# A change to a kernel

A Trainium2 kernel in Tile. Each change is traced through the code before it is run; then its result is given, and at the end why.

## The inputs

From the reference program:

~~~python
kernel_name = 'mk_flamingo_gated_d1_seqx_r4_21e41c'
~~~

The reference program's inputs, by name, type and shape:

~~~text
x: float32 [8, 256, 512]
ctx_2048: float32 [8, 256, 512]
g_xattn: float32 [1]
g_ffn: float32 [1]
L0_ffn_norm_w: float32 [512]
L0_ffn_gate_w: float32 [16, 512]
L0_ffn_gate_b: float32 [16]
L0_ffn_w1: float32 [16, 1024, 512]
L0_ffn_b1: float32 [16, 1024]
L0_ffn_w2: float32 [16, 512, 512]
L0_ffn_b2: float32 [16, 512]
~~~

## The kernel

This version passes the check below. Parts that the changes do not touch are left out, as marked.

~~~python
from contextlib import ExitStack
import concourse.bass as bass
import concourse.tile as tile
from concourse import mybir
from concourse.bass import ts
from concourse.masks import make_identity
from concourse._compat import with_exitstack
F32 = mybir.dt.float32
I32 = mybir.dt.int32
U32 = mybir.dt.uint32
AF = mybir.ActivationFunctionType
ALU = mybir.AluOpType
AX = mybir.AxisListType
PSUM = bass.MemoryType.PSUM
P = 128
ALPHA = 1.702
# ... lines 17 to 25 stand in the diff
    tc: tile.TileContext,
    x: bass.AP,
    kv: bass.AP,
    g_xattn: bass.AP,
    g_ffn: bass.AP,
    norm_w: bass.AP,
    gate_w: bass.AP,
    gate_b: bass.AP,
    w1: bass.AP,
    b1: bass.AP,
    w2: bass.AP,
    b2: bass.AP,
    out: bass.AP,
):
    nc = tc.nc
    B, D, N = x.shape
    E, _, HC, _, I = w1.shape
    H = N
    IC = I // P
    DC = D // P
    NCH = N // P
# ... lines 47 to 56 stand in the diff
    one = ctx.enter_context(tc.tile_pool(name="one", bufs=1))
    ps_h = ctx.enter_context(tc.tile_pool(name="ps_h", bufs=4, space=PSUM))
    ps_y = ctx.enter_context(tc.tile_pool(name="ps_y", bufs=2, space=PSUM))
# ... lines 60 to 70 stand in the diff
    nc.scalar.dma_start(out=gf_raw, in_=g_ffn.partition_broadcast(P))
    nw = const.tile([P, HC], F32, name="nw")
    nc.scalar.dma_start(out=nw, in_=norm_w)
    gw = const.tile([P, HC, E], F32, name="gw")
# ... lines 75 to 81 stand in the diff
    make_identity(nc, ident)
    ones = const.tile([P, P], F32, name="ones")
    nc.gpsimd.memset(ones, 1.0)
    ahead = const.tile([P, P], F32, name="ahead")
    nc.gpsimd.affine_select(
        out=ahead,
        in_=ones,
        pattern=[[1, P]],
        compare_op=ALU.is_gt,
        fill=0.0,
        base=0,
        channel_multiplier=-1,
    )
    eps = const.tile([P, 1], F32, name="eps")
    nc.gpsimd.memset(eps, EPS)
    eps2 = const.tile([P, 1], F32, name="eps2")
    nc.gpsimd.memset(eps2, EPS * EPS)
    upto = const.tile([P, P], F32, name="upto")
    nc.gpsimd.iota(
        upto, [[1, P]], base=0, channel_multiplier=0,
        allow_small_or_imprecise_dtypes=True,
    )
    part = const.tile([P, 1], F32, name="part")
    nc.gpsimd.iota(
        part, [[0, 1]], base=0, channel_multiplier=1,
        allow_small_or_imprecise_dtypes=True,
    )
    tok = const.tile([P, NT], F32, name="tok")
    nc.gpsimd.iota(
# ... lines 111 to 141 stand in the diff
    for h in range(2):
        nc.gpsimd.dma_start(
            out=table.rearrange("(h p r) c -> h p (r c)", h=2, p=P)[h], in_=empty
        )
    gx = const.tile([P, 1], F32, name="gx")
    nc.scalar.activation(gx, gx_raw, AF.Tanh)
    gf = const.tile([P, 1], F32, name="gf")
    nc.scalar.activation(gf, gf_raw, AF.Tanh)
    taken = [
        const.tile([P, DC, E], F32, name=f"taken{b}") for b in range(B + 1)
    ]
    nc.gpsimd.memset(taken[0], 0.0)
# ... lines 154 to 180 stand in the diff
            xs[b] = ap.tile([P, DC, N], F32, tag="x", name=f"xs{b}", bufs=4)
            nc.sync.dma_start(
                out=xs[b], in_=x[b].rearrange("(c p) n -> p c n", p=P)
            )
            kvs[b] = ap.tile([P, DC, N], F32, tag="kv", name=f"kv{b}", bufs=3)
            nc.sync.dma_start(
                out=kvs[b], in_=kv[b].rearrange("(c p) n -> p c n", p=P)
# ... lines 188 to 201 stand in the diff
                st = ap.tile([P, 6], F32, tag="st", name=f"st{kind}_{b}_{c}", bufs=3)
                nc.vector.bn_stats(st, xs[b][:, c, :])
                nc.vector.bn_aggr(mv[:, c, :], st)
            return mv
        def first_norm(b):
            mv = stats(b, 1)
            sd = ap.tile([P, DC], F32, tag="sd1", name=f"sd1_{b}")
            nc.scalar.activation(sd, mv[:, :, 1], AF.Sqrt, bias=eps)
            rs = ap.tile([P, DC], F32, tag="rs1", name=f"rs1_{b}")
            nc.vector.reciprocal(rs, sd)
            q = ap.tile([P, DC, N], F32, tag="q", name=f"q{b}")
            for c in range(DC):
                nc.vector.tensor_scalar(
                    q[:, c, :],
                    xs[b][:, c, :],
                    mv[:, c, 0:1],
                    rs[:, c : c + 1],
                    ALU.subtract,
                    ALU.mult,
                )
            return q
        def scores(b, q):
            kvT = ap.tile([P, NCH, D], F32, tag="kvT", name=f"kvT{b}")
            for n0 in range(0, NCH, 2):
                pt = ps_t.tile([P, 2, D], F32, tag="t", name=f"pkv{b}_{n0}")
                for k in range(2):
                    for c in range(DC):
                        nc.tensor.transpose(
                            pt[:, k, ts(c, P)], kvs[b][:, c, ts(n0 + k, P)], ident
                        )
                nc.scalar.copy(kvT[:, n0 : n0 + 2, :], pt)
            sc = ap.tile([P, NCH, N], F32, tag="sc", name=f"sc{b}")
            for n in range(NCH):
                ps = ps_h.tile([P, N], F32, tag="h", name=f"psc{b}_{n}")
                for c in range(DC):
                    nc.tensor.matmul(
                        ps,
                        q[:, c, ts(n, P)],
                        kvs[b][:, c, :],
                        start=(c == 0),
                        stop=(c == DC - 1),
                    )
                nc.scalar.activation(sc[:, n, :], ps, AF.Sigmoid, scale=D**-0.5)
            return kvT, sc
        def attend(b, kvT, sc):
            for c in range(DC):
                po = ps_y.tile([P, N], F32, tag="y", name=f"pav{b}_{c}")
                for n in range(NCH):
                    nc.tensor.matmul(
                        po,
                        kvT[:, n, ts(c, P)],
                        sc[:, n, :],
                        start=(n == 0),
                        stop=(n == NCH - 1),
                    )
                nc.vector.scalar_tensor_tensor(
                    xs[b][:, c, :], po, gx, xs[b][:, c, :], ALU.mult, ALU.add
                )
        us, lgs = {}, {}
        def second_norm(b):
            mv = stats(b, 2)
            sd = ap.tile([P, 2, DC], F32, tag="sd2", name=f"sd2_{b}")
            nc.scalar.activation(sd[:, 0, :], mv[:, :, 1], AF.Sqrt, bias=eps)
            nc.scalar.activation(
                sd[:, 1, :], mv[:, :, 1], AF.Sqrt, bias=eps2, scale=1.0 + EPS
            )
            rs = ap.tile([P, 2, DC], F32, tag="rs2", name=f"rs2_{b}")
            nc.vector.reciprocal(rs, sd)
            mr = ap.tile([P, 2, DC], F32, tag="mr", name=f"mr_{b}")
            nc.vector.scalar_tensor_tensor(
                mr,
                mv[:, :, 0].unsqueeze(1).to_broadcast([P, 2, DC]),
                -1.0,
                rs,
                ALU.mult,
                ALU.mult,
            )
            us[b] = ap.tile([P, DC, H], F32, tag="u", name=f"u{b}")
            for c in range(DC):
                nc.scalar.activation(
# ... lines 282 to 284 left out
                    bias=mr[:, 1, c : c + 1],
                    scale=rs[:, 1, c : c + 1],
                )
                nc.sync.dma_start(
                    out=t_rows[ts(b * DC + c, P), :], in_=us[b][:, c, :]
                )
            ss = ap.tile([P, 2, DC], F32, tag="ss", name=f"ss{b}")
            nc.vector.tensor_scalar(ss[:, 0, :], rs[:, 0, :], gf, 1.0, ALU.mult, ALU.add)
            nc.vector.tensor_scalar(ss[:, 1, :], mr[:, 0, :], gf, None, ALU.mult)
            for c in range(DC):
                nc.scalar.activation(
# ... lines 296 to 298 left out
                    bias=ss[:, 1, c : c + 1],
                    scale=ss[:, 0, c : c + 1],
                )
                nc.scalar.dma_start(
                    out=out_rows[ts(b * DC + c, P), :], in_=xs[b][:, c, :]
                )
        def logits(b):
            tT = ap.tile([P, HC, D], F32, tag="tT", name=f"tT{b}", bufs=1)
            for c in range(DC):
                pt = ps_t.tile([P, HC, P], F32, tag="t", name=f"ptT{b}_{c}")
                for k in range(HC):
                    nc.tensor.transpose(pt[:, k, :], us[b][:, c, ts(k, P)], ident)
                nc.vector.tensor_tensor(
                    tT[:, :, ts(c, P)],
                    pt,
                    nw.unsqueeze(2).to_broadcast([P, HC, P]),
                    ALU.mult,
                )
            pl = ps_y.tile([E, D], F32, tag="y", name=f"pl{b}")
            for k in range(HC):
                nc.tensor.matmul(
                    pl, gw[:, k, :], tT[:, k, :], start=(k == 0), stop=(k == HC - 1)
                )
            lT = ap.tile([E, D], F32, tag="lT", name=f"lT{b}")
            nc.vector.tensor_scalar(lT, pl, gbc, None, ALU.add)
            plt = ps_t.tile([P, DC, E], F32, tag="t", name=f"plt{b}")
            for c in range(DC):
                nc.tensor.transpose(plt[:, c, :], lT[:, ts(c, P)], ident[0:E, 0:E])
# ... lines 327 to 329 left out
        def pick(b):
            lg = lgs.pop(b)
            top = ap.tile([P, DC, 8], F32, tag="top", name=f"top{b}")
            idx = ap.tile([P, DC, 8], U32, tag="idx", name=f"idx{b}")
            for c in range(DC):
                nc.vector.max(top[:, c, :], lg[:, c, :])
                nc.vector.max_index(idx[:, c, :], top[:, c, :], lg[:, c, :])
            idf = ap.tile([P, DC, K], F32, tag="idf", name=f"idf{b}")
            nc.vector.tensor_copy(idf, idx[:, :, 0:K])
            sel = ap.tile([P, DC, K, E], F32, tag="sel", name=f"sel{b}")
            nc.vector.tensor_tensor(
                sel,
                upto[:, 0:E].unsqueeze(1).unsqueeze(1).to_broadcast([P, DC, K, E]),
                idf.unsqueeze(3).to_broadcast([P, DC, K, E]),
                ALU.is_equal,
            )
            mask = ap.tile([P, DC, E], F32, tag="mask", name=f"mask{b}")
            nc.vector.tensor_reduce(
                mask, sel.rearrange("p c k e -> p c e k"), AX.X, ALU.add
            )
            nc.vector.tensor_tensor(
                taken[b][:, 1, :], taken[b][:, 0, :], mask[:, 0, :], ALU.add
            )
            nc.vector.tensor_tensor(
                taken[b + 1][:, 0, :], taken[b][:, 1, :], mask[:, 1, :], ALU.add
            )
            picks[b] = top, sel, mask
        def place(b):
            top, sel, mask = picks.pop(b)
            pp = ps_y.tile([P, DC, E], F32, tag="y", name=f"pp{b}")
            nc.tensor.matmul(pp, ahead, mask, start=True, stop=False)
            nc.tensor.matmul(pp, ones, taken[b], start=False, stop=True)
            pe = ap.tile([P, DC, E], F32, tag="pe", name=f"pe{b}")
            nc.vector.tensor_tensor(
                pe, pp, ebase.unsqueeze(1).to_broadcast([P, DC, E]), ALU.add
            )
            ws = ap.tile([P, DC, K, E], F32, tag="ws", name=f"ws{b}")
            nc.vector.tensor_tensor(
                ws, sel, pe.unsqueeze(2).to_broadcast([P, DC, K, E]), ALU.mult
            )
            slot = ap.tile([P, DC * K], F32, tag="slot", name=f"slot{b}")
            nc.vector.tensor_reduce(
                slot, ws.rearrange("p c k e -> p (c k) e"), AX.X, ALU.add
            )
            sloti = ap.tile([P, DC * K], I32, tag="sloti", name=f"sloti{b}", bufs=B)
            nc.vector.tensor_copy(sloti, slot)
            ex = ap.tile([P, DC, K], F32, tag="ex", name=f"ex{b}")
            nc.vector.tensor_tensor(
                ex,
                top[:, :, 0:K],
                top[:, :, 0:1].to_broadcast([P, DC, K]),
                ALU.subtract,
            )
            nc.scalar.activation(ex, ex, AF.Exp)
            sm = ap.tile([P, DC], F32, tag="sm", name=f"sm{b}")
            nc.vector.tensor_reduce(sm, ex, AX.X, ALU.add)
            nc.vector.reciprocal(sm, sm)
            pair = ap.tile([P, DC, K, 2], F32, tag="pair", name=f"pair{b}", bufs=B)
            nc.vector.scalar_tensor_tensor(
                pair[:, :, :, 1],
                ex,
                gf,
                sm.unsqueeze(2).to_broadcast([P, DC, K]),
                ALU.mult,
                ALU.mult,
            )
            nc.vector.tensor_copy(
                pair[:, :, :, 0],
                tok[:, ts(b, DC)].unsqueeze(2).to_broadcast([P, DC, K]),
            )
            for c in range(DC):
                for k in range(K):
                    j = c * K + k
                    put = nc.gpsimd.indirect_dma_start(
                        out=table,
                        out_offset=bass.IndirectOffsetOnAxis(
                            ap=sloti[:, j : j + 1], axis=0
                        ),
                        in_=pair[:, c, k, :],
                        in_offset=None,
                    )
                    for other in puts:
                        tc.declare_no_dep(
                            put.ins, other.ins, reason="each slot is written once"
                        )
                    puts.append(put)
        puts = []
        made, held = {}, {}
        made[0] = first_norm(0)
        for b in range(B):
            if b + 2 < B:
# ... lines 421 to 428 stand in the diff
            if b > 2:
                place(b - 3)
            if b > 0:
                attend(b - 1, *held.pop(b - 1))
                second_norm(b - 1)
            if b > 1:
                logits(b - 2)
                pick(b - 2)
        place(B - 3)
        attend(B - 1, *held.pop(B - 1))
        second_norm(B - 1)
        logits(B - 2)
        pick(B - 2)
        place(B - 2)
        logits(B - 1)
        pick(B - 1)
# ... lines 445 to 457 stand in the diff
    held_tiles = {
        tag: [pool.tile(shape, F32, name=f"{tag}{i}") for i in range(n)]
# ... lines 460 to 466 stand in the diff
    ]
    held_tiles["t"] = [
        ps_t.tile([P, HC, P], F32, tag="t", name=f"pt{i}") for i in range(2)
    ]
# ... lines 471 to 757 stand in the diff
    "g_xattn",
    "g_ffn",
    "L0_ffn_norm_w",
    "L0_ffn_gate_w",
    "L0_ffn_gate_b",
    "L0_ffn_w1",
    "L0_ffn_b1",
    "L0_ffn_w2",
    "L0_ffn_b2",
]
def _laid_out(name, a):
    if name == "L0_ffn_norm_w":
        return a.reshape(-1, P).T
    if name == "L0_ffn_gate_w":
        return a.reshape(a.shape[0], -1, P).transpose(2, 1, 0)
    if name == "L0_ffn_w1":
        e, o, h = a.shape
        return a.reshape(e, o // 2, 2, h // P, P).transpose(0, 4, 3, 2, 1)
    if name == "L0_ffn_b1":
        e, o = a.shape
        return a.reshape(e, o // 2 // P, P, 2).transpose(2, 0, 3, 1)
    if name == "L0_ffn_w2":
        e, d, i = a.shape
        return a.reshape(e, d, i // P, P).transpose(0, 3, 2, 1)
    return a
def kernel(**inputs):
    import numpy as _np
    import concourse.bacc as _bacc
    import concourse.tile as _tile
    from concourse import mybir as _mybir
    from concourse.bass_utils import run_bass_kernel_spmd as _run
    nc = _bacc.Bacc("TRN2", target_bir_lowering=False, num_devices=1)
    arrays, args = {}, []
    for name in _INS:
        a = _np.ascontiguousarray(_laid_out(name, _np.asarray(inputs[name])))
        arrays[f"in_{name}_dram"] = a
        args.append(
            nc.dram_tensor(
                f"in_{name}_dram", a.shape, _mybir.dt.from_np(a.dtype), kind="ExternalInput"
            ).ap()
        )
    shape = inputs["x"].shape
    o = nc.dram_tensor("out_0_dram", shape, F32, kind="ExternalOutput").ap()
    with _tile.TileContext(nc) as tc:
        kernel_body(tc, *args, o)
    r = _run(nc, [arrays], core_ids=[0])
    return r.results[0]["out_0_dram"]
~~~

## The check

Each version is built for the chip and then run in the instruction-level simulator with its race detector on. The run must end, and the outputs must be finite and agree with the reference within bounds. A version can fail by a data race, a semaphore race, a deadlock, NaN or inf, wrong values, a read of memory that it has not written, or a refusal by the build. The simulator fills memory that was never written with NaN and refuses most reads of bytes that still belong to an earlier tile. Tile gives a tile its slot at its first write; tiles of one tag take their slots in the order in which the code first writes them, while other ready work may be reordered; a deadlock over slots is found when the kernel is built. The race detector takes semaphore waits and drains, with what follows from them, as order. Queue order serves between TensorE's matmuls and transposes, except in the row-tile case below; on another engine it does not order a compute instruction's write after an earlier compute instruction's read, whatever the distance. It also counts as data races, when nothing orders them, two engines on one PSUM bank and 32-partition quadrant, reads included; two matmuls from different row tiles of one tiling mode into one bank and quadrant; and two Pool instructions in which different Q7 cores both read or both write the same 16 partitions, the cores being counted from each operand's start partition. A wait on an engine's compute instruction covers its earlier compute instructions. Most reads of SBUF or PSUM bytes last written under another tensor's name are refused, padding included.

## Change 1, to the kernel above

~~~diff
--- before.py
+++ after.py
@@ -17,9 +17,7 @@
 LIMIT = 7.0
 EPS = 1e-5
 TOP_K = 4
-GELU_TOP = 6.9999529
 SLOTS = 3
-REASON = "the experts of blocks and slots are ordered by their numbers"
 @with_exitstack
 def kernel_body(
     ctx: ExitStack,
@@ -47,10 +45,9 @@
     NT = B * DC
     T = NT * P
     K = TOP_K
-    MAXB = T * K // P + E
-    ROWS = E * NT + 2
-    SURE = T * K // P
-    assert MAXB <= P
+    R = 4
+    GRAIN = 32
+    ROWS = E * NT
     out_rows = out.rearrange("b d n -> (b d) n")
     const = ctx.enter_context(tc.tile_pool(name="const", bufs=1))
     ring = ctx.enter_context(tc.tile_pool(name="ring", bufs=1))
@@ -60,11 +57,9 @@
     ps_t = ctx.enter_context(tc.tile_pool(name="ps_t", bufs=2, space=PSUM))
     t_rows = tc.dram_tile([T, H], F32, name="t_rows")
     table = tc.dram_tile([ROWS * P, 2], F32, name="table")
-    bias_rows = tc.dram_tile([E, 3, I], F32, name="bias_rows")
     w1r = ring.tile([P, SLOTS, HC, 2, I], F32, name="w1r")
     w2r = ring.tile([P, SLOTS, IC, H], F32, name="w2r")
-    br = ring.tile([P, SLOTS, 3, I], F32, name="br")
-    assert H == I
+    br = ring.tile([P, SLOTS, H], F32, name="br")
     gx_raw = const.tile([P, 1], F32, name="gx_raw")
     gf_raw = const.tile([P, 1], F32, name="gf_raw")
     nc.scalar.dma_start(out=gx_raw, in_=g_xattn.partition_broadcast(P))
@@ -75,7 +70,6 @@
     nc.scalar.dma_start(out=gw, in_=gate_w)
     b1s = const.tile([P, E, 2, IC], F32, name="b1s")
     nc.scalar.dma_start(out=b1s, in_=b1)
-    nc.scalar.dma_start(out=bias_rows[:, 2, :], in_=b2)
     gbc = const.tile([E, 1], F32, name="gbc")
     nc.scalar.dma_start(out=gbc, in_=gate_b.unsqueeze(1))
     ident = const.tile([P, P], F32, name="ident")
@@ -111,31 +105,22 @@
         tok, [[P, NT]], base=0, channel_multiplier=1,
         allow_small_or_imprecise_dtypes=True,
     )
-    steps = const.tile([P, NT - 1], F32, name="steps")
+    groups = const.tile([P, P // NT - 1], F32, name="groups")
     nc.gpsimd.iota(
-        steps, [[P, NT - 1]], base=P, channel_multiplier=0,
+        groups, [[NT, P // NT - 1]], base=NT, channel_multiplier=0,
         allow_small_or_imprecise_dtypes=True,
     )
-    laps = const.tile([P, E // SLOTS], F32, name="laps")
-    nc.gpsimd.iota(
-        laps, [[SLOTS, E // SLOTS]], base=SLOTS, channel_multiplier=0,
-        allow_small_or_imprecise_dtypes=True,
-    )
+    nc.vector.tensor_scalar(groups, groups, part, None, ALU.is_le)
+    ahead_of = const.tile([P, 1], F32, name="ahead_of")
+    nc.vector.tensor_reduce(ahead_of, groups, AX.X, ALU.add)
+    nc.vector.scalar_tensor_tensor(
+        ahead_of, ahead_of, -float(NT), part, ALU.mult, ALU.add
+    )
+    nc.vector.tensor_scalar(ahead_of, ahead_of, float(P), None, ALU.mult)
     ebase = const.tile([P, E], F32, name="ebase")
     nc.gpsimd.iota(
         ebase, [[T, E]], base=0, channel_multiplier=0,
         allow_small_or_imprecise_dtypes=True,
-    )
-    upper = const.tile([P, E, E], F32, name="upper")
-    nc.gpsimd.memset(upper, 1.0)
-    nc.gpsimd.affine_select(
-        out=upper,
-        in_=upper,
-        pattern=[[1, E], [-1, E]],
-        compare_op=ALU.is_ge,
-        fill=0.0,
-        base=0,
-        channel_multiplier=0,
     )
     empty = const.tile([P, ROWS], F32, name="empty")
     nc.gpsimd.memset(empty, 0.0)
@@ -154,27 +139,11 @@
     nc.vector.tensor_scalar(
         b1s[:, :, 1, :], b1s[:, :, 1, :], 1.0, None, ALU.add
     )
-    def load_hidden(e, slot, **kw):
-        return nc.sync.dma_start(
-            out=w1r[:, bass.ds(slot, 1)],
-            in_=w1[bass.ds(e, 1)].rearrange("o p c s i -> p o c s i"),
-            **kw,
-        )
-    def load_output(e, slot, **kw):
-        return [
-            nc.sync.dma_start(
-                out=w2r[:, bass.ds(slot, 1)],
-                in_=w2[bass.ds(e, 1)].rearrange("o p c h -> p o c h"),
-                **kw,
-            ),
-            nc.sync.dma_start(
-                out=br[:, bass.ds(slot, 1)].rearrange("p o s i -> p (o s i)"),
-                in_=bias_rows[bass.ds(e, 1)]
-                .rearrange("o s i -> (o s i)")
-                .partition_broadcast(P),
-                **kw,
-            ),
-        ]
+    def load_hidden(e):
+        nc.sync.dma_start(out=w1r[:, e % SLOTS], in_=w1[e])
+    def load_output(e):
+        nc.sync.dma_start(out=w2r[:, e % SLOTS], in_=w2[e])
+        nc.sync.dma_start(out=br[:, e % SLOTS], in_=b2[e].partition_broadcast(P))
     with tc.tile_pool(name="att", bufs=2) as ap:
         xs, kvs = {}, {}
         def load(b):
@@ -188,14 +157,6 @@
             )
         load(0)
         load(1)
-        pb1 = ps_t.tile([P, P], F32, tag="t", name="pb1")
-        nc.tensor.transpose(pb1, b1s.rearrange("p e s c -> p (e s c)"), ident)
-        b1t = ap.tile([P, P], F32, tag="b1t", name="b1t", bufs=1)
-        nc.vector.tensor_copy(b1t, pb1)
-        nc.sync.dma_start(
-            out=bias_rows[:, 0:2, :].rearrange("e s (c i) -> e (s c) i", i=P),
-            in_=b1t,
-        )
         def stats(b, kind):
             mv = ap.tile([P, DC, 2], F32, tag=f"mv{kind}", name=f"mv{kind}_{b}", bufs=3)
             for c in range(DC):
@@ -421,8 +382,8 @@
                 load(b + 2)
             if b == 2:
                 for e in range(SLOTS):
-                    load_hidden(e, e)
-                    load_output(e, e)
+                    load_hidden(e)
+                    load_output(e)
             held[b] = scores(b, made.pop(b))
             if b + 1 < B:
                 made[b + 1] = first_norm(b + 1)
@@ -445,13 +406,12 @@
         place(B - 1)
     moe = ctx.enter_context(tc.tile_pool(name="moe", bufs=1))
     turns_of = {
-        "xg": (moe, [P, H], 3),
-        "xT": (moe, [P, HC, P], 2),
-        "ga": (moe, [P, I], 2),
-        "gl": (moe, [P, I], 2),
-        "v": (moe, [P, I], 2),
-        "act": (moe, [P, I], 2),
-        "aT": (moe, [P, IC, P], 2),
+        "xg": (moe, [P, H], R),
+        "xT": (moe, [P, HC, R * P], 1),
+        "act": (moe, [P, IC, R * P], 1),
+        "ga": (moe, [P, R * P], 2),
+        "gl": (moe, [P, R * P], 2),
+        "v": (moe, [P, R * P], 2),
         "yb": (moe, [P, H], 2),
         "yo": (moe, [P, H], 3),
     }
@@ -460,7 +420,7 @@
         for tag, (pool, shape, n) in turns_of.items()
     }
     held_tiles["h"] = [
-        ps_h.tile([P, I], F32, tag="h", name=f"ph{i}") for i in range(4)
+        ps_h.tile([P, R * P], F32, tag="h", name=f"ph{i}") for i in range(4)
     ]
     held_tiles["y"] = [
         ps_y.tile([P, H], F32, tag="y", name=f"py{i}") for i in range(2)
@@ -471,287 +431,227 @@
     def buf(tag, b):
         tiles = held_tiles[tag]
         return tiles[b % len(tiles)]
+    nc.gpsimd.memset(buf("xT", 0), 0.0)
     def small(name, *shape, dtype=F32):
         return one.tile(list(shape), dtype, name=name)
     pcnt = ps_y.tile([P, E], F32, tag="y", name="pcnt")
     nc.tensor.matmul(pcnt, ones, taken[B][:, 0, :], start=True, stop=True)
-    cnt = small("cnt", P, E)
-    nc.vector.tensor_copy(cnt, pcnt)
-    over = small("over", P, E, NT - 1)
+    cnti = small("cnti", P, E, dtype=I32)
+    nc.vector.tensor_copy(cnti[0:1], pcnt[0:1])
+    HB = E * NT // P
+    wide = small("wide", P, HB, P // NT, NT)
+    nc.vector.tensor_copy(
+        wide,
+        taken[B][:, 0, :]
+        .rearrange("p (h e) -> p h e", h=HB)
+        .unsqueeze(3)
+        .to_broadcast([P, HB, P // NT, NT]),
+    )
+    pw = ps_y.tile([P, HB], F32, tag="y", name="pw")
+    for h in range(HB):
+        nc.tensor.matmul(
+            pw[:, h : h + 1],
+            wide[:, h].rearrange("p e b -> p (e b)"),
+            ones[:, 0:1],
+            start=True,
+            stop=True,
+        )
+    lim = small("lim", P, HB)
+    nc.vector.tensor_scalar(lim, pw, ahead_of, None, ALU.subtract)
+    full = small("full", P, HB, P)
     nc.vector.tensor_tensor(
-        over,
-        cnt.unsqueeze(2).to_broadcast([P, E, NT - 1]),
-        steps.unsqueeze(1).to_broadcast([P, E, NT - 1]),
-        ALU.is_gt,
-    )
-    nb = small("nb", P, E)
-    nc.vector.tensor_reduce(nb, over, AX.X, ALU.add)
-    nc.vector.tensor_scalar(nb, nb, 1.0, None, ALU.add)
-    run = small("run", P, E, E)
-    nc.vector.tensor_tensor(
-        run, upper, nb.unsqueeze(1).to_broadcast([P, E, E]), ALU.mult
-    )
-    ends = small("ends", P, E)
-    nc.vector.tensor_reduce(ends, run, AX.X, ALU.add)
-    past = small("past", P, MAXB, E)
-    nc.vector.tensor_tensor(
-        past[0:1],
-        ends[0:1].unsqueeze(1).to_broadcast([1, MAXB, E]),
-        upto[0:1, 0:MAXB].unsqueeze(2).to_broadcast([1, MAXB, E]),
-        ALU.is_le,
-    )
-    erow = small("erow", P, MAXB)
-    nc.vector.tensor_reduce(erow[0:1], past[0:1], AX.X, ALU.add)
-    nc.vector.tensor_scalar(erow[0:1], erow[0:1], float(E - 1), None, ALU.min)
-    meta = small("meta", P, 4, MAXB, dtype=I32)
-    rowf = small("rowf", P, 3, MAXB)
-    turns = small("turns", P, MAXB)
-    whole = small("whole", P, MAXB, E // SLOTS)
-    nc.vector.tensor_tensor(
-        whole[0:1],
-        erow[0:1].unsqueeze(2).to_broadcast([1, MAXB, E // SLOTS]),
-        laps[0:1].unsqueeze(1).to_broadcast([1, MAXB, E // SLOTS]),
-        ALU.is_ge,
-    )
-    nc.vector.tensor_reduce(turns[0:1], whole[0:1], AX.X, ALU.add)
+        full,
+        upto.unsqueeze(1).to_broadcast([P, HB, P]),
+        lim.unsqueeze(2).to_broadcast([P, HB, P]),
+        ALU.is_lt,
+    )
+    got = small("got", P, HB, P, 2)
+    nc.sync.dma_start(
+        out=got.rearrange("p h s c -> p h (s c)"),
+        in_=table.rearrange("(h p s) c -> p h (s c)", h=HB, p=P),
+    )
+    ids = small("ids", P, HB, P)
     nc.vector.scalar_tensor_tensor(
-        turns[0:1], turns[0:1], -float(SLOTS), erow[0:1], ALU.mult, ALU.add
-    )
-    nc.vector.tensor_copy(meta[0:1, 0, :], turns[0:1])
-    nc.vector.memset(meta[0:1, 1:4, 0:1], 0)
-    nc.vector.tensor_tensor(
-        rowf[0:1, 0, 1:MAXB], erow[0:1, 1:MAXB], erow[0:1, 0 : MAXB - 1], ALU.is_gt
-    )
-    nc.vector.scalar_tensor_tensor(
-        rowf[0:1, 1, 1:MAXB],
-        erow[0:1, 0 : MAXB - 1],
-        float(E - SLOTS) - 0.5,
-        rowf[0:1, 0, 1:MAXB],
-        ALU.is_lt,
-        ALU.mult,
-    )
+        ids, got[:, :, :, 0], -float(T), full, ALU.add, ALU.mult
+    )
+    gts = small("gts", P, HB, P)
+    nc.vector.tensor_tensor(gts, got[:, :, :, 1], full, ALU.mult)
+    pid = ps_t.tile([P, 2, HB * P], F32, tag="t", name="pid")
+    for h in range(HB):
+        nc.tensor.transpose(pid[:, 0, ts(h, P)], ids[:, h], ident)
+    for h in range(HB):
+        nc.tensor.transpose(pid[:, 1, ts(h, P)], gts[:, h], ident)
+    idsG = small("idsG", P, HB * P, dtype=I32)
     nc.vector.tensor_scalar(
-        rowf[0:1, 2, 1:MAXB],
-        erow[0:1, 0 : MAXB - 1],
-        float(SLOTS),
-        float(E - 1),
-        ALU.add,
-        ALU.min,
-    )
-    nc.vector.tensor_copy(meta[0:1, 1:3, 1:MAXB], rowf[0:1, 1:3, 1:MAXB])
-    nc.vector.tensor_copy(meta[0:1, 3, 1:MAXB], meta[0:1, 0, 0 : MAXB - 1])
-    toti = small("toti", P, 1, dtype=I32)
-    nc.vector.tensor_copy(toti[0:1], ends[0:1, E - 1 : E])
-    pb_ = small("pastp", P, E)
-    nc.vector.tensor_scalar(pb_, ends, part, None, ALU.is_le)
-    ecol = small("ecol", P, 1)
-    nc.vector.tensor_reduce(ecol, pb_, AX.X, ALU.add)
-    nc.vector.tensor_tensor(pb_, pb_, nb, ALU.mult)
-    jcol = small("jcol", P, 1)
-    nc.vector.tensor_reduce(jcol, pb_, AX.X, ALU.add)
-    nc.vector.tensor_tensor(jcol, part, jcol, ALU.subtract)
-    mine = small("mine", P, E)
-    nc.vector.tensor_scalar(mine, upto[:, 0:E], ecol, None, ALU.is_equal)
-    lim = small("lim", P, E)
-    nc.vector.tensor_tensor(lim, mine, cnt, ALU.mult)
-    limc = small("limc", P, 1)
-    nc.vector.tensor_reduce(limc, lim, AX.X, ALU.add)
-    nc.vector.scalar_tensor_tensor(limc, jcol, -float(P), limc, ALU.mult, ALU.add)
-    rowc = small("rowc", P, 1)
-    nc.vector.scalar_tensor_tensor(rowc, ecol, float(NT), jcol, ALU.mult, ALU.add)
-    nc.vector.tensor_scalar(rowc, rowc, float(E * NT), None, ALU.min)
-    rowi = small("rowi", P, 1, dtype=I32)
-    nc.vector.tensor_copy(rowi, rowc)
-    got = small("got", P, P, 2)
-    nc.gpsimd.indirect_dma_start(
-        out=got[0:MAXB].rearrange("p s c -> p (s c)"),
-        out_offset=None,
-        in_=table.rearrange("(r s) c -> r (s c)", s=P),
-        in_offset=bass.IndirectOffsetOnAxis(ap=rowi[0:MAXB, :], axis=0),
-    )
-    full = small("full", P, P)
-    nc.vector.tensor_scalar(full[0:MAXB], upto[0:MAXB], limc[0:MAXB], None, ALU.is_lt)
-    ids = small("ids", P, P)
-    nc.vector.scalar_tensor_tensor(
-        ids[0:MAXB], got[0:MAXB, :, 0], -float(T), full[0:MAXB], ALU.add, ALU.mult
-    )
-    gts = small("gts", P, P)
-    nc.vector.tensor_tensor(gts[0:MAXB], got[0:MAXB, :, 1], full[0:MAXB], ALU.mult)
-    pid = ps_t.tile([P, 2, P], F32, tag="t", name="pid")
-    nc.tensor.transpose(pid[:, 0, 0:MAXB], ids[0:MAXB], ident[0:MAXB, 0:MAXB])
-    nc.tensor.transpose(pid[:, 1, 0:MAXB], gts[0:MAXB], ident[0:MAXB, 0:MAXB])
-    idsT = small("idsT", P, MAXB, dtype=I32)
-    nc.vector.tensor_scalar(idsT, pid[:, 0, 0:MAXB], float(T), None, ALU.add)
-    idsG = small("idsG", P, MAXB, dtype=I32)
-    nc.vector.tensor_scalar(
-        idsG, pid[:, 0, 0:MAXB], float(T), float(T - 1), ALU.add, ALU.min
-    )
-    gtsT = small("gtsT", P, MAXB)
-    nc.vector.tensor_copy(gtsT, pid[:, 1, 0:MAXB])
-    pe_at, dve_at, loads = {}, {}, {}
-    def read(engine, r, b, top):
-        return nc.values_load(
-            meta[0:1, r, b : b + 1],
-            engines=[engine],
-            min_val=0,
-            max_val=top,
-            skip_runtime_bounds_check_because="the block table clamps its values",
-        )
-    ET = mybir.EngineType
-    xgs, xTs, acts = {}, {}, {}
-    def fetch(b):
-        xg = buf("xg", b)
+        idsG, pid[:, 0, :], float(T), float(T - 1), ALU.add, ALU.min
+    )
+    idsT = small("idsT", P, HB * P, dtype=I32)
+    nc.vector.tensor_scalar(idsT, pid[:, 0, :], float(T), None, ALU.add)
+    gtsT = small("gtsT", P, HB * P)
+    nc.vector.tensor_copy(gtsT, pid[:, 1, :])
+    def fetch(e, b, k):
+        q = e * NT + b + k
         nc.gpsimd.indirect_dma_start(
-            out=xg,
+            out=buf("xg", k),
             out_offset=None,
             in_=t_rows,
-            in_offset=bass.IndirectOffsetOnAxis(ap=idsG[:, b : b + 1], axis=0),
+            in_offset=bass.IndirectOffsetOnAxis(ap=idsG[:, q : q + 1], axis=0),
         )
-        xgs[b] = xg
-    def turn(b):
-        px = buf("t", 2 * b)
-        xg = xgs.pop(b)
-        for k in range(HC):
-            nc.tensor.transpose(px[:, k, :], xg[:, ts(k, P)], ident)
-        xT = buf("xT", b)
+    def turn(k):
+        px = buf("t", k)
+        xg = buf("xg", k)
+        for h in range(HC):
+            nc.tensor.transpose(px[:, h, :], xg[:, ts(h, P)], ident)
         nc.vector.tensor_tensor(
-            xT, px, nw.unsqueeze(2).to_broadcast([P, HC, P]), ALU.mult
+            buf("xT", 0)[:, :, ts(k, P)],
+            px,
+            nw.unsqueeze(2).to_broadcast([P, HC, P]),
+            ALU.mult,
         )
-        xTs[b] = xT
-    last = {}
-    def loaded(key, b, ins):
-        for earlier in loads.get(key, {}).values():
-            tc.declare_no_dep(ins.ins, earlier.ins, reason=REASON)
-        loads.setdefault(key, {})[b] = ins
-    def behind(key, b, ins):
-        for step, load in loads.get(key, {}).items():
-            if step != b - SLOTS + 1:
-                tc.declare_no_dep(ins.ins, load.ins, reason=REASON)
-        load = loads.get(key, {}).get(b - SLOTS + 1)
-        if load is not None:
-            tc.add_manual_dep(
-                ins.ins,
-                load.ins.name,
-                mybir.DependencyInfo(
-                    mybir.DependencyClass.Sync, mybir.DependencyReason.DATA
-                ),
-                reason=REASON,
-            )
-    def refill_hidden(b):
-        go = read(ET.SP, 1, b, 1)
-        e = read(ET.SP, 2, b, E - 1)
-        s = read(ET.SP, 3, b, SLOTS - 1)
-        loaded("w1", b, load_hidden(e, s, cond=go))
-        last[b] = go, e, s
-    def refill_output(b):
-        go, e, s = last.pop(b)
-        lw, lb = load_output(e, s, cond=go)
-        loaded("w2", b, lw)
-        loaded("b", b, lb)
-    def hidden(b, held):
-        s = read(ET.PE, 0, b, SLOTS - 1)
-        halves = []
-        xT = xTs.pop(b)
-        for h in range(2):
-            ph = buf("h", 2 * b + h)
-            for k in range(HC):
-                m = nc.tensor.matmul(
-                    ph,
-                    xT[:, k, :],
-                    w1r[:, bass.ds(s, 1), k, h, :].rearrange("p o i -> p (o i)"),
-                    start=(k == 0),
-                    stop=(k == HC - 1),
-                )
-                behind("w1", b, m)
-            halves.append(ph)
-            if h == 0 and held:
-                flip(b - 1)
-        d = read(ET.DVE, 0, b, SLOTS - 1)
-        bias = [
-            br[:, bass.ds(d, 1), h, :].rearrange("p o i -> p (o i)") for h in range(3)
-        ]
-        ga = buf("ga", b)
-        behind("b", b, nc.vector.tensor_tensor(ga, halves[0], bias[0], ALU.add))
-        gl = buf("gl", b)
-        nc.scalar.activation(gl, ga, AF.Gelu_apprx_sigmoid)
-        v = buf("v", b)
-        behind("b", b, nc.vector.tensor_tensor(v, halves[1], bias[1], ALU.add))
-        nc.vector.tensor_scalar(v, v, 1.0 + LIMIT, 1.0 - LIMIT, ALU.min, ALU.max)
-        act = buf("act", b)
-        nc.vector.scalar_tensor_tensor(act, gl, GELU_TOP, v, ALU.min, ALU.mult)
-        acts[b] = act, s, bias[2]
-    def flip(b):
-        act, s, bias = acts.pop(b)
-        pa = buf("t", 2 * b + 1)
-        for k in range(IC):
-            nc.tensor.transpose(pa[:, k, :], act[:, ts(k, P)], ident)
-        aT = buf("aT", b)
-        nc.scalar.copy(aT, pa)
-        acts[b] = aT, s, bias
-    def combine(b):
-        aT, s, bias = acts.pop(b)
-        py = buf("y", b)
-        for k in range(IC):
-            m = nc.tensor.matmul(
+    def hidden(e, n):
+        xT, act = buf("xT", 0), buf("act", 0)
+        for i in range(IC):
+            halves = []
+            for h in range(2):
+                ph = buf("h", 2 * i + h)
+                for k in range(HC):
+                    nc.tensor.matmul(
+                        ph[:, 0:n],
+                        w1r[:, e % SLOTS, k, h, ts(i, P)],
+                        xT[:, k, 0:n],
+                        start=(k == 0),
+                        stop=(k == HC - 1),
+                    )
+                halves.append(ph)
+            ga, gl, v = buf("ga", i), buf("gl", i), buf("v", i)
+            nc.vector.tensor_scalar(
+                ga[:, 0:n],
+                halves[0][:, 0:n],
+                b1s[:, e, 0, i : i + 1],
+                LIMIT,
+                ALU.add,
+                ALU.min,
+            )
+            nc.scalar.activation(gl[:, 0:n], ga[:, 0:n], AF.Gelu_apprx_sigmoid)
+            nc.vector.tensor_scalar(
+                v[:, 0:n],
+                halves[1][:, 0:n],
+                b1s[:, e, 1, i : i + 1],
+                1.0 + LIMIT,
+                ALU.add,
+                ALU.min,
+            )
+            nc.vector.scalar_tensor_tensor(
+                act[:, i, 0:n], v[:, 0:n], 1.0 - LIMIT, gl[:, 0:n], ALU.max, ALU.mult
+            )
+    def combine(e, b, k):
+        q = e * NT + b + k
+        py = buf("y", k)
+        act = buf("act", 0)
+        for i in range(IC):
+            nc.tensor.matmul(
                 py,
-                aT[:, k, :],
-                w2r[:, bass.ds(s, 1), k, :].rearrange("p o i -> p (o i)"),
-                start=(k == 0),
-                stop=(k == IC - 1),
-            )
-            behind("w2", b, m)
-        yb = buf("yb", b)
-        behind("b", b, nc.vector.tensor_tensor(yb, py, bias, ALU.add))
-        y = buf("yo", b)
-        nc.scalar.activation(y, yb, AF.Copy, scale=gtsT[:, b : b + 1])
+                act[:, i, ts(k, P)],
+                w2r[:, e % SLOTS, i, :],
+                start=(i == 0),
+                stop=(i == IC - 1),
+            )
+        yb = buf("yb", k)
+        nc.vector.tensor_tensor(yb, py, br[:, e % SLOTS, :], ALU.add)
+        y = buf("yo", k)
+        nc.scalar.activation(y, yb, AF.Copy, scale=gtsT[:, q : q + 1])
         nc.gpsimd.indirect_dma_start(
             out=out_rows,
-            out_offset=bass.IndirectOffsetOnAxis(ap=idsT[:, b : b + 1], axis=0),
+            out_offset=bass.IndirectOffsetOnAxis(ap=idsT[:, q : q + 1], axis=0),
             in_=y,
             in_offset=None,
             compute_op=ALU.add,
             bounds_check=T - 1,
             oob_is_err=False,
         )
+    rows_of = []
+    def by_size(e, b, sizes):
+        if len(sizes) == 1:
+            hidden(e, sizes[0])
+            return
+        half = len(sizes) // 2
+        with tc.If(rows_of[e] > b * P + sizes[half - 1]) as larger:
+            by_size(e, b, sizes[half:])
+        with larger.Else():
+            by_size(e, b, sizes[:half])
+    def some(e, b, k, sure, most, what):
+        while k < min(sure, most):
+            what(k)
+            k += 1
+        if k < most:
+            with tc.If(rows_of[e] > (b + k) * P):
+                what(k)
+                some(e, b, k + 1, 0, most, what)
+    def chunk(e, b, sizes, sure, most, following):
+        if following is not None:
+            e1, b1_, sure1, most1 = following
+            for k in range(most1):
+                fetch(e1, b1_, k)
+        by_size(e, b, sizes)
+        if following is not None:
+            some(e1, b1_, 0, min(sure1, 2), 2, turn)
+        combine(e, b, 0)
+        if following is not None:
+            some(e1, b1_, 2, sure1, most1, turn)
+        some(e, b, 1, sure, most, lambda k: combine(e, b, k))
+    def span(least, most):
+        return list(range(least, most + 1, GRAIN))
+    PLANS = [
+        (4 * P, [(0, span(2 * P, 4 * P), 1, 4)]),
+        (5 * P, [(0, [2 * P], 2, 2), (2, span(2 * P + GRAIN, 3 * P), 3, 3)]),
+        (6 * P, [(0, [3 * P], 3, 3), (3, span(2 * P + GRAIN, 3 * P), 3, 3)]),
+        (8 * P, [(0, [4 * P], 4, 4), (4, span(2 * P + GRAIN, 4 * P), 3, 4)]),
+        (
+            12 * P,
+            [(0, [4 * P], 4, 4), (4, [4 * P], 4, 4), (8, [2 * P, 4 * P], 1, 4)],
+        ),
+        (
+            16 * P,
+            [(b, [4 * P], 4, 4) for b in (0, 4, 8)] + [(12, [4 * P], 1, 4)],
+        ),
+    ]
+    assert PLANS[-1][0] == T
+    def expert(e, plans):
+        most, chunks = plans[0]
+        if len(plans) > 1:
+            with tc.If(rows_of[e] > most) as larger:
+                expert(e, plans[1:])
+            with larger.Else():
+                expert(e, plans[:1])
+            return
+        for n, (b, sizes, sure, blocks) in enumerate(chunks):
+            if n + 1 < len(chunks):
+                b1_, _, sure1, blocks1 = chunks[n + 1]
+                following = e, b1_, sure1, blocks1
+            elif e + 1 < E:
+                following = e + 1, 0, 1, R
+            else:
+                following = None
+            chunk(e, b, sizes, sure, blocks, following)
     with tc.manual_schedule():
-        used = nc.values_load(
-            toti[0:1, 0:1],
-            min_val=SURE,
-            max_val=MAXB,
-            skip_runtime_bounds_check_because="the block table clamps its values",
-        )
-        def step(b):
-            if b + 2 < MAXB:
-                fetch(b + 2)
-            if b > 0:
-                refill_hidden(b)
-            hidden(b, b > 0)
-            if b + 1 < MAXB:
-                turn(b + 1)
-            if b > 0:
-                combine(b - 1)
-                refill_output(b)
-        def end(b):
-            flip(b)
-            combine(b)
-        def rest(b):
-            if b == MAXB:
-                end(b - 1)
-                return
-            kept = dict(acts)
-            with tc.If(used > b) as more:
-                step(b)
-                rest(b + 1)
-            acts.clear()
-            acts.update(kept)
-            with more.Else():
-                end(b - 1)
-        fetch(0)
-        fetch(1)
-        turn(0)
-        for b in range(SURE):
-            step(b)
-        rest(SURE)
+        for e in range(E):
+            rows_of.append(
+                nc.values_load(
+                    cnti[0:1, e : e + 1],
+                    min_val=0,
+                    max_val=T,
+                    skip_runtime_bounds_check_because="a row goes to an expert once",
+                )
+            )
+        for k in range(R):
+            fetch(0, 0, k)
+        for k in range(R):
+            turn(k)
+        for e in range(E):
+            expert(e, PLANS)
+            if e + SLOTS < E:
+                load_hidden(e + SLOTS)
+                load_output(e + SLOTS)
 _INS = [
     "x",
     "ctx_2048",
~~~

### Trace

1. The hunks, in order.
 - Constants: `GELU_TOP` and `REASON` go. `R = 4`, `GRAIN = 32` and `ROWS = E * NT` come in.
 - `bias_rows` goes, and `br` shrinks to `[P, SLOTS, H]`.
 - `steps`, `laps` and `upper` go. `groups` and `ahead_of` come in.
 - Loads become static, using slot `e % SLOTS`; the `pb1` transpose and its DRAM write go.
 - moe tags: `xg` 4, `xT` 1 and `act` 1 (wide), `ga/gl/v` `[P, R*P]`; `aT` goes.
 - The `h` PSUM tiles become `[P, R * P]`.
 - The block table is rebuilt from `wide`, `pw`, `lim`, `full`, `got`, `ids`, `gts`, `pid`.
 - The block loop becomes a per-expert loop with `tc.If` on `rows_of[e]`, choosing a plan and a column count `n`.

2. Shapes. `assert PLANS[-1][0] == T` with last entry `16 * P` gives T = 2048 and NT = 16. `taken` uses columns 0 and 1, so DC = 2 and B = 8. The old `pb1` needed E·2·IC = 128 and the old assert H == I = N. With N = 512, IC = HC = 4, E = 16 and HB = 2. The mean count per expert is 2048·4/16 = 512.

3. Constants. `ROWS` is 256, so each half of `table` takes 128 partitions × 128 rows × 2 = 256 floats, the width of `empty`. `groups` is 16, 32 … 112; `is_le part` summed is floor(p/16). `ahead_of` becomes (p mod 16)·128. `part` is written by its iota before this use. Closed.

4. Does `pw` hold the right count? `wide[:, h]` broadcasts expert h·8+e over 16 blocks, so output partition e·16+b gets that expert's total. Two `start=True` matmuls share a bank, but each is a complete one-shot group on its own column; the Trainium skill's PSUM page says such a start clears bits, not data. `lim` is count − 128·b. Row (h·128+p)·128+s of `table` is expert h·8+p/16, block p%16, so `got` agrees, and after the transposes column q = e·16+b is the one read by `fetch` and `combine`. `pid` is 2·256·4 = 2048 bytes, one bank. Closed.

5. Arithmetic. `ga` is clamped at 7 before the gelu, replacing the later `GELU_TOP` clamp. The second half has its +1 already in `b1s`, is cut at 8, then at −6 by `1.0 - LIMIT`. The hidden matmul puts hidden units on partitions, which agrees with `b1s[:, e, h, i : i + 1]`, and `act[:, i, ts(k, P)]` is then directly the stationary operand. `n` is at most 512, one bank. No VectorE operation takes two PSUM inputs. Closed.

6. Plans against counts. `by_size` takes the larger half when rows exceed `b * P + sizes[half - 1]`, so the chosen size is at least the remaining rows. The 5P plan covers 513–640 rows: 256, then 257–384 with sizes 288–384. The 6P, 8P, 12P and 16P plans likewise cover their ranges. No row is omitted.

7. Is `xT` written wherever `hidden` reads it? Before the loop `turn(k)` runs for k = 0..3, and `nc.gpsimd.memset(buf("xT", 0), 0.0)` covers all 512 columns anyway. Later skipped turns leave finite old columns. This suspicion is closed by the memset.

8. The same question for `act`. Its only writer is `act[:, i, 0:n]` in `hidden`. Its reader is `act[:, i, ts(k, P)]` in `combine`, always 128 full columns. `n` moves in steps of 32 and the reader in steps of 128. No memset of `act` stands in the diff.

9. By hand for expert 0.
 - 450 rows: plan 4P, n = 480. `some` reaches k = 3 since 450 > 384, and reads columns 384–511. Columns 480–511 have never been written.
 - 540 rows: chunk 0 writes 0–255 and combines blocks 0 and 1. Chunk 1 has 284 rows, so n = 288, while `sure` = 3 reads columns 0–383. Columns 288–383 are unwritten.
 - 500 rows: n = 512, everything is written.
 - 700 rows: chunk 0 writes 384 and chunk 1 reads at most 384. This is safe, and so are the larger plans.

10. Does masking help? The extra rows get id T and are dropped by `bounds_check=T - 1`, and their gate is 0. That protects DRAM only. The stationary operand is still read from unwritten bytes. The `moe` pool opens after the `att` block ends, so those bytes are either never written or were last written under an attention tile's name. Either is refused. Later experts become safe only once an earlier one has written enough columns, such as with n = 512.

11. Can the data avoid it? For expert 0 under the 4P or 5P plans it is avoided when the final `n` is a multiple of 128, roughly one in four over evenly spread counts above 256; near 512 the interval 481–512 is a fairly likely safe one. Each later expert up to the first full write repeats the trial. The actual counts are not printed.

12. Remaining places. `load_hidden(e + SLOTS)` overwrites slot e % 3 after expert e in program order, and Tile puts in the wait. `fetch` overwrites `xg` after its turns. `ga/gl/v` use two buffers and `h` four over i. moe holds 8+8+8+12+4+6 = 46 KiB against 40 before, while `br` falls by 12 KiB. Sixteen `values_load` results stay live on every engine; the register limit is not given by the Trainium skill, so this is a residual build risk.

13. Weighing. Block table, arithmetic, rings and plans hold. The fault is the 128-wide read of `act` after a 32-granular write with no initialisation; it depends on the counts but is met for most values around the mean, in expert 0 or soon after. The forecast is a refused read of unwritten or foreign bytes in the first `combine` calls.

Verdict before the run: it reads memory that it has not written, or goes out of bounds (chance of passing: 27 in 100).

### Result

The version read memory that it had not written, or went out of bounds.

~~~text
RuntimeError: Attempt to read data for sbuf tensor act0_1512 (id: 307) accessed memory that's potentially conflicting with
  - kv6_603 (line 154, id: 136)
~~~

## Trying a fix

Steps 8 to 10 found this: `act0` is `buf("act", 0)`, read 128 columns wide in `combine` after a 32-granular write, over bytes last written as `kv6`. It needs the initial fill that `xT` already receives, before the branches.

~~~diff
--- before.py
+++ after.py
@@ -433,4 +433,5 @@
         return tiles[b % len(tiles)]
     nc.gpsimd.memset(buf("xT", 0), 0.0)
+    nc.gpsimd.memset(buf("act", 0), 0.0)
     def small(name, *shape, dtype=F32):
         return one.tile(list(shape), dtype, name=name)
~~~

The fill gives all 2048 elements per partition of `act` to its own name before any branch, so a tail column holds zero or an older finite product; its row is dropped by `bounds_check=T - 1`. No space is added, and Tile orders the fill after the attention tiles. What remains is a fault that the refused read hid, such as a race across the branches or wrong values in later experts; that is thought the smaller risk. Chance of passing: 84 in 100.

The patched version passed the check.

The pass confirms that the missing fill of `act` was what the check refused. With the patch all bytes of `act0` carry its own name before any branch, so the read is legal. By the code the fill only quiets the check: the rows that are stored are the same without it. The patched version was not run on a chip. It gives up no part of the change, and the cost is one Pool fill. No other place to mend shows: `turn` writes whole blocks of `xT`, and `ga`, `gl` and `v` are read only over `0:n`.

## Why change 1 failed

The deciding rule comes from the check: most reads of bytes last written under another tensor's name are refused, whatever becomes of the value. Before the change each `act` was a `[P, I]` tile that one operation wrote whole before its transposes. By the code only the checker objects: a stationary column reaches its own output row alone, and a surplus row is dropped at the store (chip not run).

The trace in hindsight. Steps 8 and 9 decided it: a write of `0:n` in 32s against a read in 128s, with no memset of `act`. Step 10 named the two possible owners of the bytes; the message settles on an attention tile. Step 2 took N = 512 and E = 16 without deriving them, though the printed shapes agree: `pid` within a 2 KiB bank needs HB ≤ 2. Step 11 left the counts open; the result settles that at least one read met foreign bytes. Step 12's doubt about sixteen live `values_load` results is settled for the build, since the patched version keeps them.

To carry over. When a change writes only part of a tile and a later instruction may read more of it, check that every byte read has been written under the tile's own name first; dropping the surplus rows at the store does not make the read legal for the checker.
